# A change to a kernel

A Trainium2 kernel in Tile for eight cores. Each change is traced through the code before it is run; then its result is given, and at the end why.

## The inputs

From the reference program:

~~~python
kernel_name = 'mk_sandwich_d1_jaxref_r8_494994'
~~~

The reference program's inputs, by name, type and shape, before any split over the cores:

~~~text
L0_attn_x: bfloat16 [4, 1024, 128]
L0_attn_w_down_q: bfloat16 [64, 128]
L0_attn_w_down_kv: bfloat16 [64, 128]
L0_attn_w_up_q: bfloat16 [1024, 64]
L0_attn_w_up_k: bfloat16 [1024, 64]
L0_attn_w_up_v: bfloat16 [1024, 64]
L0_attn_w_out: bfloat16 [128, 1024]
L0_attn_ln_scale: bfloat16 [128]
L0_attn_ln_bias: bfloat16 [128]
L0_ffn_router_kernel_DE: bfloat16 [128, 8]
L0_ffn_kernel_gating_EDF: bfloat16 [8, 128, 256]
L0_ffn_kernel_up_EDF: bfloat16 [8, 128, 256]
L0_ffn_kernel_down_EFD: bfloat16 [8, 256, 128]
~~~

## The kernel

This version passes the check below. Lines that stand in the diff are not repeated here, as marked.

~~~python
# ... lines 1 to 14 stand in the diff
    inv = 1.0 / 10000.0 ** (np.arange(0, 64, 2, dtype=np.float32) / 64)
    fr = np.outer(np.arange(1024, dtype=np.float32), inv)
    cos = np.concatenate([np.cos(fr), np.cos(fr)], -1)[:, ::2].T
# ... lines 18 to 24 stand in the diff
            for two in range(2):
                row = h * 64 + 2 * i + two
# ... lines 27 to 33 stand in the diff
    out = outs[0]
    rope_np, cst_np = _tables()
    rope_d = nc.inline_tensor(rope_np, name="rope_tab")
    cst_d = nc.inline_tensor(cst_np, name="cst_tab")
    x_d = ins[pre + "x"]
    import contextlib
# ... lines 40 to 325 stand in the diff
~~~

## The check

Each version is built for the chip and then run in the instruction-level simulator with its race detector on. The run must end, and the outputs must be finite and agree with the reference within bounds. A version can fail by a data race, a semaphore race, a deadlock, NaN or inf, wrong values, a read of memory that it has not written, or a refusal by the build. The simulator fills memory that was never written with NaN and refuses most reads of bytes that still belong to an earlier tile. Tile gives a tile its slot at its first write; tiles of one tag take their slots in the order in which the code first writes them, while other ready work may be reordered; a deadlock over slots is found when the kernel is built.

## Change 1, to the kernel above

~~~diff
--- before.py
+++ after.py
@@ -1,14 +1,15 @@
 import numpy as np
 from concourse import bass, mybir
 dt = mybir.dt
-F16, BF, F32, I32 = dt.float16, dt.bfloat16, dt.float32, dt.int32
+F16, BF, F32 = dt.float16, dt.bfloat16, dt.float32
 ACT = mybir.ActivationFunctionType
 ALU = mybir.AluOpType
-AX = mybir.AxisListType
 PSUM = bass.MemoryType.PSUM
 EPS = 1e-5
-NP_ = 8
-CHUNKS = [(0, 256), (256, 128), (384, 128)]
+NJ = 4
+OWN_POS = [0, 1, 5, 7]
+PAR_POS = [2, 3, 4, 6]
+SEGS = [(256, 256), (0, 128), (128, 128), (512, 256), (768, 128), (896, 128)]
 def input_shard_spec():
     return {"L0_attn_x": (("core_a", "core_b"), None, None)}
 def _tables():
@@ -18,7 +19,14 @@
     sin = np.concatenate([np.sin(fr), np.sin(fr)], -1)[:, ::2].T
     C = np.concatenate([cos, cos, cos, cos], 0)
     S = np.concatenate([-sin, sin, -sin, sin], 0)
-    rope = np.stack([C, S], 1).reshape(128, 2, 2, 512).transpose(2, 0, 1, 3)
+    tab = np.stack([C, S], 1)
+    rope = np.zeros((2, 128, 2, 1024), np.float32)
+    for half in range(2):
+        for t in range(4):
+            own = half * 512 + 4 * np.arange(128) + t
+            par = (1 - half) * 512 + 4 * np.arange(128) + t
+            rope[half, :, :, OWN_POS[t] * 128 : OWN_POS[t] * 128 + 128] = tab[:, :, own]
+            rope[half, :, :, PAR_POS[t] * 128 : PAR_POS[t] * 128 + 128] = tab[:, :, par]
     perm = np.zeros((128, 256), np.float32)
     for h in range(2):
         for i in range(32):
@@ -27,7 +35,7 @@
                 perm[row, h * 64 + two * 32 + i] = 1
                 perm[row, 128 + h * 64 + (1 - two) * 32 + i] = 1
     cst = np.concatenate([np.eye(128, dtype=np.float32), perm], 1)
-    return np.ascontiguousarray(rope).astype(np.float16), cst.astype(np.float16)
+    return rope.astype(np.float16), cst.astype(np.float16)
 def kernel(tc, ins, outs):
     nc = tc.nc
     pre = "L0_attn_"
@@ -40,286 +48,424 @@
     st = contextlib.ExitStack()
     with st:
         cp = st.enter_context(tc.tile_pool(name="const", bufs=1))
-        wp = st.enter_context(tc.tile_pool(name="work", bufs=3))
+        wp = st.enter_context(tc.tile_pool(name="work", bufs=4))
         pS = st.enter_context(tc.tile_pool(name="pS", bufs=2, space=PSUM))
         pO = st.enter_context(tc.tile_pool(name="pO", bufs=1, space=PSUM))
-        pM = st.enter_context(tc.tile_pool(name="pM", bufs=3, space=PSUM))
+        pM = st.enter_context(tc.tile_pool(name="pM", bufs=2, space=PSUM))
+        pY = st.enter_context(tc.tile_pool(name="pY", bufs=1, space=PSUM))
+        snd01 = cp.tile([128, 2, 128], F16, name="snd01")
+        snd2 = cp.tile([128, 1, 128], F16, name="snd2")
+        snd3 = cp.tile([128, 1, 128], F16, name="snd3")
+        rcv01 = cp.tile([128, 8, 256], F16, name="rcv01")
+        rcv2 = cp.tile([128, 8, 128], F16, name="rcv2")
+        rcv3 = cp.tile([128, 8, 128], F16, name="rcv3")
+        mine = cp.tile([128, 4, 128], BF, name="mine")
+        every = [cp.tile([128, 8, 128], BF, name=f"every{t}") for t in range(4)]
+        cc = st.enter_context(
+            tc.collective(
+                replica_groups=[list(range(8))],
+                shared_outs=[rcv01[:], rcv2[:], rcv3[:]] + [e[:] for e in every],
+                sems=7,
+            )
+        )
+        st.enter_context(tc.manual_schedule())
         def mm(o, l, r, start=True, stop=True, **kw):
             return nc.tensor.matmul(o, l, r, start=start, stop=stop, **kw)
-        def bank(dtype=F32, name="m"):
-            return pM.tile([128, 512 if dtype == F32 else 1024], dtype, name=name, tag="m")
+        def bank(tag="m", dtype=F32):
+            if tag == "m":
+                return pM.tile([128, 512 if dtype == F32 else 1024], dtype, name="bm", tag="m")
+            return {"pt": Y[:, 256:512].bitcast(F16), "ao": Y[:, 128:256], "py": Y[:, 0:128]}[tag]
+        Y = pY.tile([128, 512], F32, name="Y")
+        held = set()
+        def lock(name):
+            while name in held:
+                yield
+            held.add(name)
         pid = nc.sync.partition_id()
         half = nc.sync.snap(pid & 1)
+        ppid = nc.gpsimd.partition_id()
+        ph = nc.gpsimd.snap(1 - (ppid & 1))
+        pr = nc.s_assert_within(ppid >> 1, 0, 3)
         x_sb = cp.tile([128, 8, 128], BF, name="x_sb")
         cst = cp.tile([128, 384], F16, name="cst")
-        rope = cp.tile([128, 2, 2, 512], F16, name="rope")
-        x3 = x_d[0, :, :].rearrange("(g t p) d -> g p t d", g=2, p=128)
-        nc.sync.dma_start(out=x_sb[:, 0:4, :], in_=x3[bass.ds(half, 1)].squeeze(0) if False else x_d[0, bass.ds(half * 512, 512), :].rearrange("(t p) d -> p t d", p=128))
+        rope = cp.tile([128, 2, 1024], F16, name="rope")
+        xo = x_d[0, bass.ds(half * 512, 512), :].rearrange("(p t) d -> p t d", t=4)
+        xp = x_d[0, bass.ds((1 - half) * 512, 512), :].rearrange("(p t) d -> p t d", t=4)
+        nc.sync.dma_start(out=x_sb[:, 0:2, :], in_=xo[:, 0:2, :])
+        nc.sync.dma_start(out=x_sb[:, 2:4, :], in_=xp[:, 0:2, :])
         wdn = cp.tile([128, 128], BF, name="wdn")
+        nc.scalar.dma_start(out=cst[:], in_=cst_d[:, :])
         nc.scalar.dma_start(out=wdn[0:64, :], in_=ins[pre + "w_down_q"][:, :])
         nc.scalar.dma_start(out=wdn[64:128, :], in_=ins[pre + "w_down_kv"][:, :])
-        nc.scalar.dma_start(out=cst[:], in_=cst_d[:, :])
         sb2 = cp.tile([128, 2], BF, name="sb2")
-        nc.scalar.dma_start(out=sb2[:, 0:1], in_=ins[pre + "ln_scale"][:].unsqueeze(1))
-        nc.scalar.dma_start(out=sb2[:, 1:2], in_=ins[pre + "ln_bias"][:].unsqueeze(1))
-        nc.sync.dma_start(out=x_sb[:, 4:8, :], in_=x_d[0, bass.ds((1 - half) * 512, 512), :].rearrange("(t p) d -> p t d", p=128))
-        wqk = cp.tile([128, 8, 128], BF, name="wqk")
-        nc.scalar.dma_start(out=wqk[:, :, 0:64], in_=ins[pre + "w_up_q"][:, :].rearrange("(t p) c -> p t c", p=128))
-        nc.scalar.dma_start(out=wqk[:, :, 64:128], in_=ins[pre + "w_up_k"][:, :].rearrange("(t p) c -> p t c", p=128))
-        nc.sync.dma_start(out=rope[:, 0, :, :], in_=rope_d[bass.ds(half, 1), :, :, :].rearrange("o p a b -> p (o a) b"))
-        nc.sync.dma_start(out=rope[:, 1, :, :], in_=rope_d[bass.ds(1 - half, 1), :, :, :].rearrange("o p a b -> p (o a) b"))
-        wo = cp.tile([128, 1024], BF, name="wo")
-        nc.gpsimd.dma_start(out=wo[:], in_=ins[pre + "w_out"][:, :])
-        wv = cp.tile([128, 8, 128], BF, name="wv")
+        nc.gpsimd.dma_start(out=sb2[:, 0:1], in_=ins[pre + "ln_scale"][:].unsqueeze(1))
+        nc.gpsimd.dma_start(out=sb2[:, 1:2], in_=ins[pre + "ln_bias"][:].unsqueeze(1))
+        wqk = cp.tile([128, 4, 128], BF, name="wqk")
+        nc.sync.dma_start(out=wqk[:, :, 0:64], in_=ins[pre + "w_up_q"][bass.ds(half * 512, 512), :].rearrange("(t p) c -> p t c", p=128))
+        nc.sync.dma_start(out=wqk[:, :, 64:128], in_=ins[pre + "w_up_k"][bass.ds(half * 512, 512), :].rearrange("(t p) c -> p t c", p=128))
+        nc.sync.dma_start(out=x_sb[:, 4::2, :], in_=xp[:, 2:4, :])
+        nc.sync.dma_start(out=x_sb[:, 5::2, :], in_=xo[:, 2:4, :])
+        for a in range(2):
+            nc.sync.dma_start(
+                out=rope[:, :, 512 * a : 512 * a + 512],
+                in_=rope_d[bass.ds(half, 1), :, :, 512 * a : 512 * a + 512].rearrange("o p a b -> p (o a) b"),
+            )
+        cka = cp.tile([128, 8, 65], F16, name="cka")
+        nc.gpsimd.memset(cka[:, :, 64:65], 1.0)
+        wv = cp.tile([128, 4, 128], BF, name="wv")
         nc.gpsimd.memset(wv[:], 0.0)
-        wv_d = ins[pre + "w_up_v"][:, :].rearrange("(t h p) c -> h p t c", h=2, p=64)
-        nc.gpsimd.dma_start(out=wv[0:64, :, 0:64], in_=wv_d[0])
-        nc.gpsimd.dma_start(out=wv[64:128, :, 64:128], in_=wv_d[1])
-        wr = cp.tile([128, 8], BF, name="wr")
-        nc.gpsimd.dma_start(out=wr[:], in_=ins["L0_ffn_router_kernel_DE"][:, :])
-        wg = cp.tile([128, 8, 256], BF, name="wg")
-        wu = cp.tile([128, 8, 256], BF, name="wu")
-        wdw = cp.tile([128, 8, 2, 128], BF, name="wdw")
-        nc.gpsimd.dma_start(out=wg[:], in_=ins["L0_ffn_kernel_gating_EDF"][:, :, :].rearrange("e d f -> d e f"))
-        nc.gpsimd.dma_start(out=wu[:], in_=ins["L0_ffn_kernel_up_EDF"][:, :, :].rearrange("e d f -> d e f"))
-        nc.gpsimd.dma_start(out=wdw[:], in_=ins["L0_ffn_kernel_down_EFD"][:, :, :].rearrange("e (a p) d -> p e a d", p=128))
+        nhalf = cp.tile([128, 4], F32, name="nhalf")
+        nc.gpsimd.memset(nhalf[:], -0.5)
         ident = cst[:, 0:128]
         perm = cst[:, 128:384]
-        def rsqrt(o, v, n, mul, add):
-            a = wp.tile([128, n], F32, name="rs_a")
-            t = wp.tile([128, n], F32, name="rs_t")
-            nc.vector.tensor_scalar(a[:], v, mul, add, ALU.mult, ALU.add)
-            nc.vector.tensor_scalar(t[:].bitcast(I32), a[:].bitcast(I32), 1, None, ALU.logical_shift_right)
-            nc.vector.tensor_scalar(o.bitcast(I32), t[:].bitcast(I32), -1.0, float(0x5F3759DF), ALU.mult, ALU.add)
-            for _ in range(3):
-                nc.vector.tensor_mul(t[:], o, o)
-                nc.vector.scalar_tensor_tensor(t[:], t[:], -0.5, a[:], ALU.mult, ALU.mult)
-                nc.vector.scalar_tensor_tensor(o, t[:], 1.5, o, ALU.add, ALU.mult)
-        def stats(src, n, name):
-            bs = wp.tile([128, n, 6], F32, name=name + "_bs")
-            mv = wp.tile([128, n, 2], F32, name=name + "_mv")
-            for i in range(n):
-                nc.vector.bn_stats(bs[:, i, :], src(i))
-                nc.vector.bn_aggr(mv[:, i, :], bs[:, i, :])
-            return mv
-        mvx = cp.tile([128, 8, 2], F32, name="mvx")
-        rh = cp.tile([128, 8], F32, name="rh")
-        ry = cp.tile([128, 4], F32, name="ry")
-        xn = cp.tile([128, 8, 128], F16, name="xn")
-        xnT = cp.tile([128, 1024], F16, name="xnT")
-        y_sb = cp.tile([128, 4, 128], F32, name="y_sb")
         wdT = cp.tile([128, 128], F16, name="wdT")
         sbf = cp.tile([128, 2], F32, name="sbf")
         bet = cp.tile([128, 1], F32, name="bet")
         nc.vector.tensor_copy(sbf[:], sb2[:])
-        ps = bank()
+        ps = bank("m")
         mm(ps[:, 0:128], wdn[:], ident)
         wdTu = cp.tile([128, 128], BF, name="wdTu")
         nc.scalar.copy(wdTu[:], ps[:, 0:128])
-        nc.vector.tensor_scalar(wdT[:], ps[:, 0:128], sbf[:, 0:1], None, ALU.mult)
-        ps = bank()
-        mm(ps[:, 0:1], wdTu[:], sb2[:, 1:2])
-        nc.vector.tensor_copy(bet[:], ps[:, 0:1])
+        nc.vector.tensor_scalar(wdT[:], ps[:, 0:128], sbf[:, 0:1], float((1.0 + EPS) ** -0.5), ALU.mult, ALU.mult)
+        mm(ps[:, 256:257], wdTu[:], sb2[:, 1:2])
+        nc.vector.tensor_copy(bet[:], ps[:, 256:257])
+        bsx = cp.tile([128, 8, 6], F32, name="bsx")
+        mvx = cp.tile([128, 8, 2], F32, name="mvx")
+        rh = cp.tile([128, 8], F32, name="rh")
+        ry = cp.tile([128, 8], F32, name="ry")
+        xn = cp.tile([128, 8, 128], F16, name="xn")
+        xnT = cp.tile([128, 1024], F16, name="xnT")
         cT = cp.tile([128, 1024], F16, name="cT")
-        cka = cp.tile([128, 8, 65], F16, name="cka")
-        nc.gpsimd.memset(cka[:, :, 64:65], 1.0)
-        bsx = cp.tile([128, 8, 6], F32, name="bsx")
-        for g in range(2):
+        wT = cp.tile([128, 4, 256], BF, name="wT")
+        def g_stats(g):
             for i in range(4 * g, 4 * g + 4):
                 nc.vector.bn_stats(bsx[:, i, :], x_sb[:, i, :])
+            for i in range(4 * g, 4 * g + 4):
                 nc.vector.bn_aggr(mvx[:, i, :], bsx[:, i, :])
-            rsqrt(rh[:, 4 * g : 4 * g + 4], mvx[:, 4 * g : 4 * g + 4, 1], 4, 1.0 + EPS, EPS * EPS)
-            pt = bank(F16)
+            s = slice(4 * g, 4 * g + 4)
+            nc.vector.tensor_scalar(rh[:, s], mvx[:, s, 1], float(EPS * EPS / (1.0 + EPS)), None, ALU.add)
+            nc.gpsimd.tensor_tensor(rh[:, s], rh[:, s], nhalf[:, 0:4], ALU.pow)
+        def g_norm(g):
+            pt = bank("m", F16)
             for i in range(4 * g, 4 * g + 4):
                 nc.vector.tensor_scalar(xn[:, i, :], x_sb[:, i, :], mvx[:, i, 0:1], rh[:, i : i + 1], ALU.subtract, ALU.mult)
                 nc.tensor.transpose(pt[:, (i % 4) * 128 : (i % 4) * 128 + 128], xn[:, i, :], ident)
+            nc.scalar.copy(xnT[:, 512 * g : 512 * g + 512], pt[:, 0:512])
+        def g_lat(g):
             sl = slice(512 * g, 512 * g + 512)
-            nc.scalar.copy(xnT[:, sl], pt[:, 0:512])
-            pc = bank()
+            pc = bank("m")
             mm(pc[:], wdT[:], xnT[:, sl])
-            nc.vector.tensor_scalar(cT[:, sl], pc[:], bet[:, 0:1], None, ALU.add)
-            pt = bank(F16)
+            nc.scalar.activation(cT[:, sl], pc[:], ACT.Identity, bias=bet[:, 0:1])
+        def g_cka(g):
+            pt = bank("pt")
             for i in range(4):
-                nc.tensor.transpose(pt[:, i * 128 : i * 128 + 128], cT[:, 512 * g + i * 128 : 512 * g + i * 128 + 128], ident)
-            nc.scalar.copy(cka[:, 4 * g : 4 * g + 4, 0:64], pt[:, 0:512].rearrange("p (t c) -> p t c", t=4)[:, :, 64:128])
-        wT = cp.tile([128, 8, 256], BF, name="wT")
-        for j2 in range(4):
-            ps = bank()
+                c0 = 512 * g + i * 128
+                nc.tensor.transpose(pt[:, i * 128 : i * 128 + 128], cT[:, c0 : c0 + 128], ident)
+            nc.vector.tensor_copy(cka[:, 4 * g : 4 * g + 4, 0:64], pt[:, 0:512].rearrange("p (t c) -> p t c", t=4)[:, :, 64:128])
+        kT = [cp.tile([128, 1024], F16, name=f"kT{j}") for j in range(NJ)]
+        qT = [cp.tile([128, 1024], F16, name=f"qT{j}") for j in range(NJ)]
+        ntag = [0]
+        def unit(j, isk, u, eng=None, tags=("m",)):
+            lo = 64 if isk else 0
+            cs = slice(256 * u, 256 * u + 256)
+            p = bank(tags[ntag[0] % len(tags)])
+            ntag[0] += 1
+            for s in range(2):
+                mm(p[:, 256 * s : 256 * s + 256], wT[lo : lo + 64, j, 128 * s : 128 * s + 128], cT[lo : lo + 64, cs])
+            t = wp.tile([128, 2, 256], F16, name="rp", bufs=4)
+            nc.vector.tensor_mul(t[:], p[:].rearrange("p (s c) -> p s c", s=2), rope[:, :, cs])
+            (eng or nc.gpsimd).tensor_add((kT if isk else qT)[j][:, cs], t[:, 0, :], t[:, 1, :])
+        rl_all = cp.tile([128, 8, 8], F32, name="rl_all")
+        blocks = []
+        for si, (q0, C) in enumerate(SEGS):
+            for j in range(NJ):
+                nb = 4 if C == 256 else 2
+                for b in range(nb):
+                    blocks.append((si, q0, C, j, b, nb))
+        Sb, Pb, Ob, Onb = {}, {}, {}, {}
+        def QK(i):
+            if i >= len(blocks):
+                return
+            si, q0, C, j, b, nb = blocks[i]
+            S = Sb[i] = pS.tile([128, 2, 512], F32, name="S")
+            nk = 512 // C
+            for kk in range(nk):
+                kt = b * nk + kk
+                for h in range(2):
+                    r = slice(64 * h, 64 * h + 64)
+                    mm(S[:, h, kk * C : kk * C + C], kT[j][r, kt * 128 : kt * 128 + 128], qT[j][r, q0 : q0 + C])
+        def EXP(i):
+            P = Pb[i] = wp.tile([128, 2, 512], BF, name="P")
+            nc.scalar.activation(P[:], Sb.pop(i)[:], ACT.Exp, scale=0.125)
+        def PV(i):
+            si, q0, C, j, b, nb = blocks[i]
+            nk, nq = 512 // C, C // 128
+            P = Pb.pop(i)
+            if b == 0:
+                Ob[0] = pO.tile([128, 512], F32, name="O")
+            Ov = Ob[0][:, 0 : 2 * nq * 66].rearrange("p (h t c) -> p h t c", h=2, t=nq)
+            for kk in range(nk):
+                kt = b * nk + kk
+                for h in range(2):
+                    for t in range(nq):
+                        mm(
+                            Ov[:, h, t, 0:65],
+                            P[:, h, kk * C + t * 128 : kk * C + t * 128 + 128],
+                            cka[:, kt, :],
+                            start=(kt == 0 and h == 0 and t == 0),
+                            stop=(kt == 7 and h == 1 and t == nq - 1),
+                            skip_group_check=True,
+                        )
+            if b == nb - 1:
+                if j == 0:
+                    Onb[si] = wp.tile([128, nq, 512], F16, name="On", bufs=3)
+                On = Onb[si]
+                t0 = q0 // 128
+                rl = rl_all[:, t0 : t0 + nq, 2 * j : 2 * j + 2].rearrange("p t h -> p h t")
+                nc.vector.reciprocal(rl, Ov[:, :, :, 64])
+                for h in range(2):
+                    nc.vector.tensor_tensor(
+                        On[:, :, j * 128 + h * 64 : j * 128 + h * 64 + 64],
+                        Ov[:, h, :, 0:64],
+                        rl[:, h, :].unsqueeze(2).to_broadcast([128, nq, 64]),
+                        ALU.mult,
+                    )
+        wo = cp.tile([128, 512], BF, name="wo")
+        M = cp.tile([128, 4, 128], F16, name="M")
+        wr = cp.tile([128, 8], BF, name="wr")
+        wg = cp.tile([128, 8, 256], BF, name="wg")
+        wu = cp.tile([128, 8, 256], BF, name="wu")
+        wdw = cp.tile([128, 8, 2, 128], BF, name="wdw")
+        def late_loads():
+            for t in (wo[0:1, 0:1], wr[0:1, 0:1], wg[0:1, 0, 0:1], wu[0:1, 0, 0:1], wdw[0:1, 0, 0, 0:1]):
+                nc.vector.tensor_copy(t, cT[0:1, 1023:1024])
+            nc.sync.dma_start(out=wo[:], in_=ins[pre + "w_out"][:, bass.ds(half * 512, 512)])
+            wv_d = ins[pre + "w_up_v"][bass.ds(half * 512, 512), :].rearrange("(t h p) c -> h p t c", h=2, p=64)
+            nc.sync.dma_start(out=wv[0:64, :, 0:64], in_=wv_d[0])
+            nc.sync.dma_start(out=wv[64:128, :, 64:128], in_=wv_d[1])
+            nc.sync.dma_start(out=wr[:], in_=ins["L0_ffn_router_kernel_DE"][:, :])
+            nc.sync.dma_start(out=wg[:], in_=ins["L0_ffn_kernel_gating_EDF"][:, :, :].rearrange("e d f -> d e f"))
+            nc.sync.dma_start(out=wu[:], in_=ins["L0_ffn_kernel_up_EDF"][:, :, :].rearrange("e d f -> d e f"))
+            nc.sync.dma_start(out=wdw[:], in_=ins["L0_ffn_kernel_down_EFD"][:, :, :].rearrange("e (a p) d -> p e a d", p=128))
+        y_sb = cp.tile([128, 4, 128], F32, name="y_sb")
+        def build_M():
+            for t in range(4):
+                i = OWN_POS[t]
+                nc.gpsimd.tensor_scalar(ry[:, t : t + 1], mvx[:, i, 1:2], EPS, None, ALU.add)
+            nc.gpsimd.tensor_tensor(ry[:, 0:4], ry[:, 0:4], nhalf[:, 0:4], ALU.pow)
+            woT = cp.tile([128, 4, 128], BF, name="woT")
+            ps = bank("m")
+            for k in range(4):
+                mm(ps[:, k * 128 : k * 128 + 128], wo[:, k * 128 : k * 128 + 128], ident)
+            yield
+            nc.vector.tensor_copy(woT[:].rearrange("p a b -> p (a b)"), ps[:])
+            yield
+            ps = bank("m")
+            for k in range(4):
+                mm(ps[:, k * 128 : k * 128 + 128], wv[:, k, :], woT[:, k, :])
+            for t in range(4):
+                i = OWN_POS[t]
+                nc.gpsimd.tensor_scalar(y_sb[:, t, :], x_sb[:, i, :], mvx[:, i, 0:1], ry[:, t : t + 1], ALU.subtract, ALU.mult)
+            yield
+            nc.vector.tensor_copy(M[:].rearrange("p a b -> p (a b)"), ps[:])
+        def out_proj(On, t, res):
+            yield from lock("pt")
+            pt = bank("pt")
+            for j in range(NJ):
+                nc.tensor.transpose(pt[:, j * 128 : j * 128 + 128], On[:, t, j * 128 : j * 128 + 128], ident)
+            yield
+            OnT = wp.tile([128, 4, 128], F16, name="OnT")
+            nc.vector.tensor_copy(OnT[:].rearrange("p a b -> p (a b)"), pt[:])
+            held.discard("pt")
+            yield
+            yield from lock("ao")
+            ao_ps = bank("ao")
+            for j in range(NJ):
+                mm(ao_ps[:, 0:128], OnT[:, j, :], M[:, j, :], start=(j == 0), stop=(j == NJ - 1))
+            yield
+            res.append(ao_ps)
+        sem_of = {}
+        def send_partial(On, tiles, snd, rcv, sem):
+            for t in tiles:
+                res = []
+                yield from out_proj(On, t, res)
+                nc.vector.tensor_copy(snd[:, t, :], res[0][:, 0:128])
+                held.discard("ao")
+            inc = cc.remote_dma_broadcast_einops(rcv[:], snd[:].rearrange("p t d -> p (t d)"), remote_sem=cc.sems[sem], repeat="R p f -> S p R f")
+            cc.wait_inc(cc.sems[sem], inc, acquire=[rcv[:]])
+        def ln_rstd(src):
+            bs = wp.tile([128, 6], F32, name="bs", bufs=4)
+            mv = wp.tile([128, 2], F32, name="mv", bufs=6)
+            r = wp.tile([128, 1], F32, name="r", bufs=6)
+            nc.vector.bn_stats(bs[:], src)
+            nc.vector.bn_aggr(mv[:], bs[:])
+            nc.vector.tensor_scalar(r[:], mv[:, 1:2], EPS, None, ALU.add)
+            nc.gpsimd.tensor_tensor(r[:], r[:], nhalf[:, 0:1], ALU.pow)
+            return mv[:, 0:1], r[:]
+        def tail(On, ti, t, rcv_ap, wait=0):
+            for _ in range(wait):
+                yield
+            res = []
+            yield from out_proj(On, ti, res)
+            yr = wp.tile([128, 128], F32, name="yr")
+            rcv, rs = rcv_ap
+            rv = rcv[:].rearrange("p (a b) f -> p a b f", b=2)[:, bass.ds(pr, 1), bass.ds(ph, 1), rs * 128 : rs * 128 + 128]
+            nc.gpsimd.tensor_add(yr[:].unsqueeze(1).unsqueeze(1), y_sb[:, t : t + 1, :].unsqueeze(1), rv)
+            ao = wp.tile([128, 128], F32, name="ao")
+            nc.vector.tensor_add(ao[:], res[0][:, 0:128], yr[:])
+            held.discard("ao")
+            m, r = ln_rstd(ao[:])
+            yield
+            x1 = wp.tile([128, 128], F32, name="x1")
+            nc.vector.tensor_scalar(x1[:], ao[:], m, r, ALU.subtract, ALU.mult)
+            nc.vector.tensor_add(x1[:], x1[:], x_sb[:, OWN_POS[t], :])
+            m, r = ln_rstd(x1[:])
+            yield
+            th = wp.tile([128, 128], F16, name="th")
+            nc.vector.tensor_scalar(th[:], x1[:], m, r, ALU.subtract, ALU.mult)
+            yield from lock("pt")
+            pt = bank("pt")
+            nc.tensor.transpose(pt[:, 0:128], th[:], ident)
+            yield
+            tT = wp.tile([128, 128], F16, name="tT")
+            nc.vector.tensor_copy(tT[:], pt[:, 0:128])
+            held.discard("pt")
+            yield
+            yield from lock("ao")
+            pl = bank("ao")
+            mm(pl[:, 0:8], tT[:], wr[:])
+            yield
+            def gate_up(e):
+                p = bank("m")
+                for f in range(2):
+                    mm(p[:, f * 128 : f * 128 + 128], wg[:, e, f * 128 : f * 128 + 128], tT[:])
+                for f in range(2):
+                    mm(p[:, 256 + f * 128 : 384 + f * 128], wu[:, e, f * 128 : f * 128 + 128], tT[:])
+                return p
+            lg = wp.tile([128, 8], F32, name="lg")
+            nc.vector.tensor_copy(lg[:], pl[:, 0:8])
+            held.discard("ao")
+            srt = wp.tile([128, 8], F32, name="srt")
+            nc.vector.max(srt[:], lg[:])
+            nm = wp.tile([128, 1], F32, name="nm")
+            nc.vector.tensor_scalar(nm[:], srt[:, 0:1], -1.0, None, ALU.mult)
+            ex = wp.tile([128, 8], F32, name="ex")
+            sm = wp.tile([128, 1], F32, name="sm")
+            nc.scalar.activation(ex[:], srt[:], ACT.Exp, bias=nm[:, 0:1], accum_out=sm[:, 0:1])
+            yield from lock("experts")
+            pgu = gate_up(0)
+            yield
+            d = wp.tile([128, 1], F32, name="d")
+            nc.vector.reciprocal(sm[:], sm[:])
+            nc.vector.scalar_tensor_tensor(d[:], ex[:, 1:2], -1.0, sm[:], ALU.add, ALU.mult)
+            tt = wp.tile([128, 1], F32, name="tt")
+            nc.scalar.activation(tt[:], d[:], ACT.Tanh, scale=-0.5)
+            W = wp.tile([128, 8], F32, name="W")
+            acc = wp.tile([128, 128], F32, name="acc")
+            prev = None
+            for e in range(9):
+                if e < 8:
+                    tg = wp.tile([128, 256], F16, name="tg")
+                    nc.scalar.activation(tg[:], pgu[:, 0:256], ACT.Tanh, scale=0.5)
+                    nxt = gate_up(e + 1) if e < 7 else None
+                if e == 0:
+                    w2 = wp.tile([128, 2], F32, name="w2")
+                    W2 = wp.tile([128, 8], F32, name="W2")
+                    nc.vector.tensor_scalar(w2[:, 0:1], tt[:], -0.25, 0.25, ALU.mult, ALU.add)
+                    nc.vector.tensor_scalar(w2[:, 1:2], tt[:], 0.5, None, ALU.mult)
+                    nc.vector.tensor_scalar(W2[:], lg[:], srt[:, 1:2], w2[:, 0:1], ALU.is_ge, ALU.mult)
+                    nc.vector.tensor_scalar(W[:], lg[:], srt[:, 0:1], w2[:, 1:2], ALU.is_equal, ALU.mult)
+                    nc.vector.tensor_add(W[:], W[:], W2[:])
+                if prev is not None:
+                    pe_, hh_ = prev
+                    py = bank("py")
+                    for f in range(2):
+                        mm(py[:, 0:128], hh_[:, f * 128 : f * 128 + 128], wdw[:, pe_, f, :], start=(f == 0), stop=(f == 1))
+                if e < 8:
+                    nc.vector.scalar_tensor_tensor(tg[:], tg[:], 1.0, pgu[:, 0:256], ALU.add, ALU.mult)
+                    hh = wp.tile([128, 256], F16, name="hh")
+                    nc.vector.tensor_mul(hh[:], tg[:], pgu[:, 256:512])
+                if prev is not None:
+                    if pe_ == 0:
+                        nc.vector.tensor_scalar(acc[:], py[:, 0:128], W[:, 0:1], None, ALU.mult)
+                    else:
+                        nc.vector.scalar_tensor_tensor(acc[:], py[:, 0:128], W[:, pe_ : pe_ + 1], acc[:], ALU.mult, ALU.add)
+                if e < 8:
+                    prev = (e, hh)
+                    pgu = nxt
+                    yield
+            held.discard("experts")
+            m, r = ln_rstd(acc[:])
+            yield
+            nc.vector.tensor_scalar(acc[:], acc[:], m, r, ALU.subtract, ALU.mult)
+            nc.vector.tensor_add(mine[:, t, :], acc[:], x1[:])
+            sem = cc.sems[3 + t]
+            inc = cc.remote_dma_broadcast_einops(every[t][:], mine[:, t, :], remote_sem=sem, repeat="R p f -> S p R f")
+            cc.wait_inc(sem, inc, acquire=[every[t][:]])
+            ov = out[:, :, :].flatten_outer_dims().rearrange("(r p t) d -> t p r d", r=8, p=128)
+            nc.sync.dma_start(out=ov[t], in_=every[t][:])
+        g_stats(0)
+        g_norm(0)
+        for j2 in range(2):
+            ps = bank("m")
             for k in range(2):
                 mm(ps[:, k * 256 : k * 256 + 256], wqk[:, 2 * j2 + k, :], perm)
-            dst = wT[:, 2 * j2 : 2 * j2 + 2, :].rearrange("p a b -> p (a b)")
-            nc.scalar.copy(dst, ps[:])
-        kT = [cp.tile([128, 1024], F16, name=f"kT{j}") for j in range(NP_)]
-        qT = [cp.tile([128, 512], F16, name=f"qT{j}") for j in range(NP_)]
-        def rope_proj(j, lo, g, dst):
-            p1, p2 = bank(), bank()
-            rhs = cT[lo : lo + 64, 512 * g : 512 * g + 512]
-            mm(p1[:], wT[lo : lo + 64, j, 0:128], rhs)
-            mm(p2[:], wT[lo : lo + 64, j, 128:256], rhs)
-            t1 = wp.tile([128, 512], F16, name="rp1")
-            t2 = wp.tile([128, 512], F16, name="rp2")
-            nc.vector.tensor_mul(t1[:], p1[:], rope[:, g, 0, :])
-            nc.vector.tensor_mul(t2[:], p2[:], rope[:, g, 1, :])
-            eng = nc.vector if j == 0 else nc.gpsimd
-            eng.tensor_add(dst, t1[:], t2[:])
-        def build_M():
-            woT = cp.tile([128, 8, 128], BF, name="woT")
-            M = cp.tile([128, 8, 128], F16, name="M")
-            for a in range(2):
-                ps = bank()
-                for k in range(4):
-                    mm(ps[:, k * 128 : k * 128 + 128], wo[:, (4 * a + k) * 128 : (4 * a + k) * 128 + 128], ident)
-                nc.vector.tensor_copy(woT[:, 4 * a : 4 * a + 4, :].rearrange("p a b -> p (a b)"), ps[:])
-            for a in range(2):
-                ps = bank()
-                for k in range(4):
-                    mm(ps[:, k * 128 : k * 128 + 128], wv[:, 4 * a + k, :], woT[:, 4 * a + k, :])
-                nc.vector.tensor_copy(M[:, 4 * a : 4 * a + 4, :].rearrange("p a b -> p (a b)"), ps[:])
-            return M
-        mine = cp.tile([128, 4, 128], BF, name="mine")
-        rl_all = cp.tile([128, 4, 16], F32, name="rl_all")
-        M = None
-        def attn_pair(q0, C, j, On):
-            nq, nk = C // 128, 512 // C
-            t0 = q0 // 128
-            O = pO.tile([128, 512], F32, name="O")
-            Ov = O[:, 0 : 2 * nq * 66].rearrange("p (h t c) -> p h t c", h=2, t=nq)
-            for g in range(8 // nk):
-                S = pS.tile([128, 2, 512], F32, name="S")
-                P = wp.tile([128, 2, 512], BF, name="P")
-                for kk in range(nk):
-                    kt = g * nk + kk
-                    for h in range(2):
-                        r = slice(64 * h, 64 * h + 64)
-                        mm(S[:, h, kk * C : kk * C + C], kT[j][r, kt * 128 : kt * 128 + 128], qT[j][r, q0 : q0 + C])
-                nc.scalar.activation(P[:], S[:], ACT.Exp, scale=0.125)
-                for kk in range(nk):
-                    kt = g * nk + kk
-                    for h in range(2):
-                        for t in range(nq):
-                            mm(
-                                Ov[:, h, t, 0:65],
-                                P[:, h, kk * C + t * 128 : kk * C + t * 128 + 128],
-                                cka[:, kt, :],
-                                start=(kt == 0 and h == 0 and t == 0),
-                                stop=(kt == 7 and h == 1 and t == nq - 1),
-                                skip_group_check=True,
-                            )
-            rl = rl_all[:, t0 : t0 + nq, 2 * j : 2 * j + 2].rearrange("p t h -> p h t")
-            nc.vector.reciprocal(rl, Ov[:, :, :, 64])
-            for h in range(2):
-                nc.vector.tensor_tensor(
-                    On[:, 0:nq, j * 128 + h * 64 : j * 128 + h * 64 + 64],
-                    Ov[:, h, :, 0:64],
-                    rl[:, h, :].unsqueeze(2).to_broadcast([128, nq, 64]),
-                    ALU.mult,
-                )
-        def tail(q0, C, On):
-            nq = C // 128
-            t0 = q0 // 128
-            ntok = C
-            ao_ps = bank(name="ao")
-            for t in range(nq):
-                pt = bank(F16)
-                for j in range(8):
-                    nc.tensor.transpose(pt[:, j * 128 : j * 128 + 128], On[:, t, j * 128 : j * 128 + 128], ident)
-                OnT = wp.tile([128, 8, 128], F16, name="OnT")
-                nc.vector.tensor_copy(OnT[:].rearrange("p a b -> p (a b)"), pt[:])
-                for j in range(8):
-                    mm(ao_ps[:, t * 128 : t * 128 + 128], OnT[:, j, :], M[:, j, :], start=(j == 0), stop=(j == 7))
-            ao = wp.tile([128, nq, 128], F32, name="ao")
-            nc.vector.tensor_add(ao[:], ao_ps[:, 0 : nq * 128].rearrange("p (t d) -> p t d", t=nq), y_sb[:, t0 : t0 + nq, :])
-            mv = stats(lambda i: ao[:, i, :], nq, "s1")
-            r1 = wp.tile([128, nq], F32, name="r1")
-            rsqrt(r1[:], mv[:, :, 1], nq, 1.0, EPS)
-            x1 = wp.tile([128, nq, 128], F32, name="x1")
-            for t in range(nq):
-                nc.vector.tensor_scalar(x1[:, t, :], ao[:, t, :], mv[:, t, 0:1], r1[:, t : t + 1], ALU.subtract, ALU.mult)
-            nc.vector.tensor_add(x1[:], x1[:], x_sb[:, t0 : t0 + nq, :])
-            mv2 = stats(lambda i: x1[:, i, :], nq, "s2")
-            r2 = wp.tile([128, nq], F32, name="r2")
-            rsqrt(r2[:], mv2[:, :, 1], nq, 1.0, EPS)
-            th = wp.tile([128, nq, 128], F16, name="th")
-            pt = bank(F16)
-            for t in range(nq):
-                nc.vector.tensor_scalar(th[:, t, :], x1[:, t, :], mv2[:, t, 0:1], r2[:, t : t + 1], ALU.subtract, ALU.mult)
-                nc.tensor.transpose(pt[:, t * 128 : t * 128 + 128], th[:, t, :], ident)
-            tT = wp.tile([128, ntok], F16, name="tT")
-            nc.vector.tensor_copy(tT[:], pt[:, 0:ntok])
-            pl = bank(name="pl")
-            for t in range(nq):
-                mm(pl[:, t * 8 : t * 8 + 8], tT[:, t * 128 : t * 128 + 128], wr[:])
-            lg = wp.tile([128, nq, 8], F32, name="lg")
-            nc.vector.tensor_copy(lg[:], pl[:, 0 : 8 * nq].rearrange("p (t e) -> p t e", t=nq))
-            srt = wp.tile([128, nq, 8], F32, name="srt")
-            for t in range(nq):
-                nc.vector.max(srt[:, t, :], lg[:, t, :])
-            ex = wp.tile([128, nq, 8], F32, name="ex")
-            nc.vector.tensor_tensor(ex[:], srt[:], srt[:, :, 0:1].to_broadcast([128, nq, 8]), ALU.subtract)
-            nc.scalar.activation(ex[:], ex[:], ACT.Exp)
-            sm = wp.tile([128, nq], F32, name="sm")
-            nc.vector.reduce_sum(sm[:], ex[:], axis=AX.X)
-            nc.vector.reciprocal(sm[:], sm[:])
-            d = wp.tile([128, nq], F32, name="d")
-            nc.vector.scalar_tensor_tensor(d[:], ex[:, :, 1], -1.0, sm[:], ALU.add, ALU.mult)
-            z = wp.tile([128, nq], F32, name="z")
-            nc.scalar.activation(z[:], d[:], ACT.Exp)
-            w1 = wp.tile([128, nq], F32, name="w1")
-            w2 = wp.tile([128, nq], F32, name="w2")
-            nc.vector.tensor_scalar(w1[:], z[:], 2.0, 2.0, ALU.mult, ALU.add)
-            nc.vector.reciprocal(w1[:], w1[:])
-            nc.vector.tensor_mul(w2[:], w1[:], z[:])
-            W = wp.tile([128, nq, 8], F32, name="W")
-            W2 = wp.tile([128, nq, 8], F32, name="W2")
-            for t in range(nq):
-                nc.vector.tensor_scalar(W[:, t, :], lg[:, t, :], srt[:, t, 0:1], w1[:, t : t + 1], ALU.is_equal, ALU.mult)
-                nc.vector.tensor_scalar(W2[:, t, :], lg[:, t, :], srt[:, t, 1:2], w2[:, t : t + 1], ALU.is_equal, ALU.mult)
-            nc.vector.tensor_add(W[:], W[:], W2[:])
-            acc = wp.tile([128, nq, 128], F32, name="acc")
-            for e in range(8):
-                pg, pu = bank(name="pg"), bank(name="pu")
-                for f in range(2):
-                    mm(pg[:, f * ntok : f * ntok + ntok], wg[:, e, f * 128 : f * 128 + 128], tT[:])
-                    mm(pu[:, f * ntok : f * ntok + ntok], wu[:, e, f * 128 : f * 128 + 128], tT[:])
-                n2 = 2 * ntok
-                th_ = wp.tile([128, n2], F16, name="th_")
-                hh = wp.tile([128, n2], F16, name="hh")
-                nc.scalar.activation(th_[:], pg[:, 0:n2], ACT.Tanh, scale=0.5)
-                nc.vector.scalar_tensor_tensor(th_[:], th_[:], 1.0, pg[:, 0:n2], ALU.add, ALU.mult)
-                nc.vector.tensor_mul(hh[:], th_[:], pu[:, 0:n2])
-                py = bank(name="py")
-                for t in range(nq):
-                    for f in range(2):
-                        mm(py[:, t * 128 : t * 128 + 128], hh[:, f * ntok + t * 128 : f * ntok + t * 128 + 128], wdw[:, e, f, :], start=(f == 0), stop=(f == 1))
-                for t in range(nq):
-                    if e == 0:
-                        nc.vector.tensor_scalar(acc[:, t, :], py[:, t * 128 : t * 128 + 128], W[:, t, e : e + 1], None, ALU.mult)
-                    else:
-                        nc.vector.scalar_tensor_tensor(acc[:, t, :], py[:, t * 128 : t * 128 + 128], W[:, t, e : e + 1], acc[:, t, :], ALU.mult, ALU.add)
-            mv3 = stats(lambda i: acc[:, i, :], nq, "s3")
-            r3 = wp.tile([128, nq], F32, name="r3")
-            rsqrt(r3[:], mv3[:, :, 1], nq, 1.0, EPS)
-            for t in range(nq):
-                nc.vector.tensor_scalar(acc[:, t, :], acc[:, t, :], mv3[:, t, 0:1], r3[:, t : t + 1], ALU.subtract, ALU.mult)
-            nc.vector.tensor_add(mine[:, t0 : t0 + nq, :], acc[:], x1[:])
-        for ci, (q0, C) in enumerate(CHUNKS):
-            On = wp.tile([128, 2, 1024], F16, name="On")
-            for j in range(NP_):
-                if ci == 0:
-                    rope_proj(j, 0, 0, qT[j][:])
-                    rope_proj(j, 64, 0, kT[j][:, 0:512])
-                    rope_proj(j, 64, 1, kT[j][:, 512:1024])
-                    if j == 1:
-                        rsqrt(ry[:], mvx[:, 0:4, 1], 4, 1.0, EPS)
-                        for i in range(4):
-                            nc.gpsimd.tensor_scalar(y_sb[:, i, :], x_sb[:, i, :], mvx[:, i, 0:1], ry[:, i : i + 1], ALU.subtract, ALU.mult)
-                        M = build_M()
-                attn_pair(q0, C, j, On)
-            tail(q0, C, On)
-        every = cp.tile([128, 8, 512], BF, name="every")
-        with tc.collective(replica_groups=[list(range(8))], shared_outs=[every[:]], sems=1) as cc:
-            (recv,) = cc.sems
-            cc.remote_dma_broadcast_einops(every[:], mine[:].rearrange("p t d -> p (t d)"), remote_sem=recv, repeat="R p f -> S p R f")
-            cc.wait_inc(recv, 16, acquire=[every[:]])
-        ov = out[:, :, :].flatten_outer_dims().rearrange("(r t p) d -> p r t d", r=8, p=128)
-        nc.sync.dma_start(out=ov, in_=every[:].rearrange("p r (t d) -> p r t d", t=4))
+            nc.scalar.copy(wT[:, 2 * j2 : 2 * j2 + 2, :].rearrange("p a b -> p (a b)"), ps[:])
+        g_lat(0)
+        g_stats(1)
+        unit(0, False, 1, nc.vector)
+        unit(0, True, 0, nc.vector)
+        g_norm(1)
+        QK(0)
+        unit(0, True, 1, nc.vector)
+        g_lat(1)
+        QK(1)
+        g_cka(0)
+        late_loads()
+        bg = []
+        nblk = len(blocks)
+        first_unit = {0: (1, 0), 1: (0, 0), 3: (2, 0), 4: (3, 0)}
+        for i in range(nblk):
+            if i == 0:
+                unit(0, True, 2, nc.vector)
+            EXP(i)
+            QK(i + 2)
+            if i == 0:
+                unit(0, True, 3, nc.vector)
+                g_cka(1)
+            if i + 4 < nblk:
+                si, q0, C, j, b, nb = blocks[i + 4]
+                tags = ("m",)
+                if b == 0 and si in first_unit:
+                    unit(j, False, first_unit[si][0], tags=tags)
+                if si == 0:
+                    unit(j, True, b, tags=tags)
+            PV(i)
+            si, q0, C, j, b, nb = blocks[i]
+            if i == 10:
+                bg.append(build_M())
+            for g in list(bg):
+                try:
+                    next(g)
+                except StopIteration:
+                    bg.remove(g)
+            if j == NJ - 1 and b == nb - 1:
+                On = Onb[si]
+                if si == 0:
+                    bg.append(send_partial(On, (0, 1), snd01, rcv01, 0))
+                elif si in (1, 2):
+                    t = si - 1
+                    bg.append(tail(On, 0, t, (rcv01, t)))
+                elif si == 3:
+                    bg.append(send_partial(On, (0,), snd2, rcv2, 1))
+                    bg.append(tail(On, 1, 2, (rcv2, 0), wait=4))
+                elif si == 4:
+                    bg.append(send_partial(On, (0,), snd3, rcv3, 2))
+                else:
+                    bg.append(tail(On, 0, 3, (rcv3, 0)))
+        while bg:
+            for g in list(bg):
+                try:
+                    next(g)
+                except StopIteration:
+                    bg.remove(g)
~~~

### Trace

1. The hunks in order.
 - Header: `I32`, `AX`, `NP_`, `CHUNKS` go; `NJ`, `OWN_POS`, `PAR_POS`, `SEGS` come.
 - `_tables`: rope becomes [2,128,2,1024], permuted by token position.
 - Pools: `wp` bufs 4, `pM` 2, new `pY` with one bank `Y` cut into `py`, `ao`, `pt`. Send and receive buffers, `every[t]`, a collective with `sems=7`, and `manual_schedule` are added.
 - Loads: own/partner interleave, half of the heads per core, late loads on sync.
 - Compute: `unit`, `QK`/`EXP`/`PV` over 64 blocks, generators `build_M`, `send_partial`, `tail`, and one output DMA per `t`.

2. PSUM space. `pS` is 2 × [128,2,512] F32, so 4 banks; `pO` is 1, `pM` 2, `pY` 1. The sum is 8, the number of banks. SBUF does not grow.

3. Does any removed name survive? `rsqrt`, `stats`, `AX.X`, `I32` and `CHUNKS` lose every user in the same hunk. `Y` is defined before the first call of `bank("pt")`. No stale name remains.

4. Token positions. `x_sb[:, 0:2]` gets own t=0,1, `x_sb[:, 2:4]` partner 0,1, `x_sb[:, 4::2]` (4,6) partner 2,3, and `x_sb[:, 5::2]` (5,7) own 2,3. These are `OWN_POS=[0,1,5,7]` and `PAR_POS=[2,3,4,6]`. Rope columns use token `half*512+4p+t`, as does `(p t) d`. The output row is `(r p t)` = r*512+4p+t. The three maps agree.

5. Is the split over heads complete? `w_up_q`, `w_up_k`, `w_up_v` rows and `w_out` columns are all taken at `half*512`. Each core handles 4 head pairs for all 1024 tokens. Segments (256,256), position 4 and position 6 belong to the partner and are sent; positions 0, 1, 5 and 7 go to `tail` as t=0..3. Receiver index `(pid>>1, 1-(pid&1))` is the partner's rank. In `tail` the own projection, the received partial and `y_sb` are added once each.

6. Are `kT`/`qT` columns written before they are read? At i=0, `unit(0, True, 2)` precedes `QK(2)`, and unit 3 precedes `QK(3)` at i=1. For i=0, block 4 is j=1, b=0, so q unit 1 and k unit 0 are traced; `QK(4)` comes at i=2. Middle: block 16 (si=1) gets q unit 0 at i=12, and its `QK` is at i=14. Last: si=4, j=3 is block 54, unit 3 at i=50, `QK` at i=52. Segments 2 and 5 use units already built. `cka` tiles 4..7 are written at i=0 and first used at `PV(2)`. All writes are ahead.

7. S and O. `QK(0)` and `QK(1)` fill both S slots; `EXP(0)` is traced before `QK(2)`. O has one slot, and the reciprocal and multiplies of one j are traced before the next j's first `PV`. The single start at kt=0, h=0, t=0 clears the bank's bits, so the other columns overwrite and then accumulate. The Trainium skill's PSUM page gives exactly this idiom: `first_mm` only on the first matmul in the bank, with disjoint columns. The two row tiles of `QK` write `S[:, 0]` and `S[:, 1]`, two different banks.

8. Can groups in `Y` clear one another's bits? `ao` runs 4 matmuls with no yield between them, and `py` runs 2. A transpose or another start therefore never falls inside an open group. Clearing touches bits and not data, so an `ao` result waiting for DVE survives a transpose into `pt`. The collision of PE with DVE in this bank is met because all three are slices of one tile, whose same-bank accesses Tile serialises. Overwriting of a live region is barred by `held`: `pt` is discarded only after its copy, `ao` only after its reader, `py` is under `experts`.

9. Is `M` ready for the first `out_proj`? `build_M` starts at i=10 and steps at 10, 11, 12, 13. `send_partial` of segment 0 is appended at i=15 and first steps at 16. It is ready.

10. Is each receive buffer acquired before it is read? Segment 0's send steps: 16 transposes, 17 copy, 18 matmuls, 19..21 the second tile, 22 broadcast and `wait_inc`. Tail t=0 is appended at 23 and reads `rcv01` at 27. `snd2`: appended at 47, stepped 48..51 with the wait at 51; tail t=2 spends four yields at 48..51 and reads at 55. `snd3`: appended at 55, steps 56..59 (tail t=2 yields once for `pt` at 57); tail t=3 starts after 63. Every read follows its wait in trace order.

11. Semaphores. Indices 0,1,2 and 3+t give seven, equal to `sems=7`; each is used once, waited for with the returned `inc`. Every core issues its broadcast before its own wait, so no cycle among cores arises. The buffers are never reused.

12. Slots of `m` during the experts: could `gate_up(e+1)` have none? At a yield only one `pgu` is live. At i=36 a unit takes the other slot and its last reader, the DVE multiply, is traced in place; `gate_up` then takes that freed slot while the old `pgu` awaits its DVE readers. Free-pool allocation satisfies this. `experts` keeps a second tail out: tail t=1 waits at 40 and enters at 41, after t=0 releases. `On` with 3 bufs: segment 3's tile is last read at 52, when only segment 4's newer tile is live.

13. Could a lock loop spin for ever? No generator holds `pt` while asking for `ao`. `experts` is requested after `ao` is discarded. Each holder releases within its own later steps, so the last `while bg` drains.

14. Arithmetic. The (1+EPS)^-0.5 factor moves into `wdT`, leaving v+EPS²/(1+EPS). With tt=tanh(-d/2), the top weight is 0.25-0.25tt+0.5tt = 0.25+0.25tt = 0.5/(1+e^d), the old `w1`; the second is 0.25-0.25tt, the old `w2`. Both match.

15. Operands. GpSimd computes only on SBUF, as in `pow` with `nhalf`, the rope adds and `yr`. `half` is a sync register used only in sync DMAs, `pr` and `ph` only in the GpSimd add. PSUM writes come only from PE. `late_loads` writes one element per tile, overwritten by the DMA that Tile orders after it. Nothing here is illegal; whether GpSimd accepts `pow`, the Trainium skill does not say.

16. Weighing. No fault was followed to a failure. The riskiest new access is the GpSimd read of `rcv` at a register-held rank, closed by `cc.wait_inc(cc.sems[sem], inc, acquire=[rcv[:]])`, traced earlier in every case. What is left is builder behaviour around `manual_schedule` and the two `m` slots. The forecast is a pass.

Verdict before the run: it passes the check (chance of passing: 77 in 100).

### Result

The version passed the check.

## Why change 1 passed

A near version deadlocked:

~~~text
concourse.bass_interp.DeadlockException: Deadlock detected!
Tile by_1265 (needed by I-1266, InstMatmult from kernel.py::73) is waiting for a slot of tag 'y' of pool 'pY' (bufs=1); all of that tag's slots are held by by_1234.
If the tiles on a line above must be live at the same time, raise bufs= for their tag or give some of them another tag.
Core 0, ins I-1267, InstMatmult from kernel.py::73 deadlocked waiting for instruction I-1266, InstMatmult from kernel.py::73 to start in instruction I-1267
Core 0, ins I-1271, InstTensorScalarPtr from kernel.py::377 deadlocked waiting for instruction I-1267, InstMatmult from kernel.py::73 to complete in instruction I-1271
[cut]
~~~

From that version to this one (the hunks that bear on the fault; 5 others are left out):

~~~diff
--- before.py
+++ after.py
@@ -73,8 +73,13 @@
             return nc.tensor.matmul(o, l, r, start=start, stop=stop, **kw)
         def bank(tag="m", dtype=F32):
-            n = 512 if dtype == F32 else 1024
             if tag == "m":
-                return pM.tile([128, n], dtype, name="bm", tag="m")
-            return pY.tile([128, n], dtype, name="by", tag="y")
+                return pM.tile([128, 512 if dtype == F32 else 1024], dtype, name="bm", tag="m")
+            return {"pt": Y[:, 256:512].bitcast(F16), "ao": Y[:, 128:256], "py": Y[:, 0:128]}[tag]
+        Y = pY.tile([128, 512], F32, name="Y")
+        held = set()
+        def lock(name):
+            while name in held:
+                yield
+            held.add(name)
         pid = nc.sync.partition_id()
         half = nc.sync.snap(pid & 1)
@@ -283,4 +291,5 @@
                 yield from out_proj(On, t, res)
                 nc.vector.tensor_copy(snd[:, t, :], res[0][:, 0:128])
+                held.discard("ao")
             inc = cc.remote_dma_broadcast_einops(rcv[:], snd[:].rearrange("p t d -> p (t d)"), remote_sem=cc.sems[sem], repeat="R p f -> S p R f")
             cc.wait_inc(cc.sems[sem], inc, acquire=[rcv[:]])
@@ -305,4 +314,5 @@
             ao = wp.tile([128, 128], F32, name="ao")
             nc.vector.tensor_add(ao[:], res[0][:, 0:128], yr[:])
+            held.discard("ao")
             m, r = ln_rstd(ao[:])
             yield
@@ -314,11 +324,14 @@
             th = wp.tile([128, 128], F16, name="th")
             nc.vector.tensor_scalar(th[:], x1[:], m, r, ALU.subtract, ALU.mult)
-            pt = bank("y", F16)
+            yield from lock("pt")
+            pt = bank("pt")
             nc.tensor.transpose(pt[:, 0:128], th[:], ident)
             yield
             tT = wp.tile([128, 128], F16, name="tT")
             nc.vector.tensor_copy(tT[:], pt[:, 0:128])
-            yield
-            pl = bank("y")
+            held.discard("pt")
+            yield
+            yield from lock("ao")
+            pl = bank("ao")
             mm(pl[:, 0:8], tT[:], wr[:])
             yield
@@ -332,4 +345,5 @@
             lg = wp.tile([128, 8], F32, name="lg")
             nc.vector.tensor_copy(lg[:], pl[:, 0:8])
+            held.discard("ao")
             srt = wp.tile([128, 8], F32, name="srt")
             nc.vector.max(srt[:], lg[:])
@@ -339,4 +353,5 @@
             sm = wp.tile([128, 1], F32, name="sm")
             nc.scalar.activation(ex[:], srt[:], ACT.Exp, bias=nm[:, 0:1], accum_out=sm[:, 0:1])
+            yield from lock("experts")
             pgu = gate_up(0)
             yield
@@ -364,5 +379,5 @@
                 if prev is not None:
                     pe_, hh_ = prev
-                    py = bank("y")
+                    py = bank("py")
                     for f in range(2):
                         mm(py[:, 0:128], hh_[:, f * 128 : f * 128 + 128], wdw[:, pe_, f, :], start=(f == 0), stop=(f == 1))
@@ -380,4 +395,5 @@
                     pgu = nxt
                     yield
+            held.discard("experts")
             m, r = ln_rstd(acc[:])
             yield
@@ -420,5 +436,5 @@
             if i + 4 < nblk:
                 si, q0, C, j, b, nb = blocks[i + 4]
-                tags = ("m", "m", "y") if i < 16 else ("m",)
+                tags = ("m",)
                 if b == 0 and si in first_unit:
                     unit(j, False, first_unit[si][0], tags=tags)
~~~

The likeliest break was the one PSUM bank left for `pt`, `ao` and `py`. In the near version, `bank("y")` gave each caller a fresh tile of tag `y` with one slot, and the generators interleave.

The message says that `by_1265` waits for a slot held by `by_1234`, and that I-1266, a matmul, cannot start. The waiting caller can be read off: I-1271 comes from line 377 of the near version, the `acc` update that reads `py`, so I-1266 and I-1267 are the two matmuls into an expert's `py`. The holder's caller is not printed. Likely it is another generator, which had written its tile and yielded before reading it. Tag `y` releases a slot only after all accessors, and the reader likely stood behind I-1271 in DVE's manually scheduled order, while I-1271 waits for I-1267, which waits for I-1266.

The passing version allocates once, `Y = pY.tile([128, 512], F32, name="Y")`, and returns slices, so no later request for a slot exists. That alone would let one generator overwrite another's live slice. `yield from lock("pt")` and `lock("ao")` prevent it, with each `held.discard` placed after the last reader is traced; `py` is written and read with no yield between. `lock("experts")` keeps two tails from each holding an `m` bank across yields.

The deciding rule is the message's: live tiles of one tag may not exceed `bufs`. A PSUM group stays whole because no yield falls inside the `ao` or `py` matmul runs.

The trace in hindsight. Step 8 decided it, with 12 and 13: slices of one tile, `held`, and no yield inside a group.

Step 10 is false in "the wait at 51". `wait_inc` by default only declares the count; the read of `rcv` through `acquire=` waits. Step 11's "its own wait" is the same slip. The order in the trace still holds.

Step 12's "a second tail out: tail t=1 waits at 40 and enters at 41" counts out: tail t=0 releases `experts` at 41 and stands ahead of t=1 in `bg`. Its "Free-pool allocation satisfies this" leaned on the builder.

The pass settles step 15's doubt whether the build takes GpSimd `pow`, and step 16's about `manual_schedule` and the two `m` slots; a chip run is not run.

To carry over. When interleaved generators share a one-slot PSUM tag under a manual schedule, check at each yield which tile is still unread; if one tile is sliced instead, check that a lock covers each slice until its last reader is traced.
